# A change to a kernel

A Trainium2 kernel in raw Bass for eight cores. Each change is traced through the code before it is run; then its result is given, and at the end why.

## The inputs

From the reference program:

~~~python
kernel_name = 'mk_adaln_d1_jaxref_1024_f83685'
def setup_inputs(seed: int = 0):
    np.random.seed(seed)
    _w = jnp.asarray
    def _L0_attn_setup():
        import jax, jax.numpy as jnp
        import numpy as np
        B, S, D_IN = (4, 2048, 1024)
        D_Q = D_K = D_V = 1024
        key = jax.random.key(seed)
        ks = jax.random.split(key, 6)
        s = lambda d: 1.0 / np.sqrt(d)
        return {'x': jax.random.normal(ks[0], (B, S, D_IN), dtype=jnp.float32), 'Wk': jax.random.normal(ks[1], (D_K, D_IN), dtype=jnp.float32) * s(D_IN), 'Wq': jax.random.normal(ks[2], (D_Q, D_IN), dtype=jnp.float32) * s(D_IN), 'Wv': jax.random.normal(ks[3], (D_V, D_IN), dtype=jnp.float32) * s(D_IN), 'Wa': jax.random.normal(ks[4], (D_Q, D_K), dtype=jnp.float32) * s(D_K), 'Wb': jax.random.normal(ks[5], (D_V, D_V), dtype=jnp.float32) * s(D_V)}
    _L0_attn_in = _L0_attn_setup()
    def _L0_ffn_setup():
        import jax, jax.numpy as jnp
        import numpy as np
        BITS = 8
        LORA_RANK = 16
        LORA_ALPHA = 32
        SCALING = LORA_ALPHA / LORA_RANK
        def fake_quant_weight(w, bits=BITS):
            qmax = 2.0 ** (bits - 1) - 1
            scale = jnp.max(jnp.abs(w)) / qmax
            wq = jnp.clip(jnp.round(w / scale), -qmax - 1, qmax) * scale
            return w + jax.lax.stop_gradient(wq - w)
        def qat_lora_linear(x, W, b, A, B):
            Wq = fake_quant_weight(W)
            base = jnp.einsum('bsi,oi->bso', x, Wq) + b
            lora = jnp.einsum('bsr,or->bso', jnp.einsum('bsi,ri->bsr', x, A), B)
            return base + SCALING * lora
        key = jax.random.key(seed)
        ks = jax.random.split(key, 9)
        d, f = (1024, 4096)
        s_in = 1.0 / np.sqrt(d)
        s_ff = 1.0 / np.sqrt(f)
        return {'hidden_states': jax.random.normal(ks[0], (4, 2048, d), jnp.float32), 'W_fc': jax.random.normal(ks[1], (f, d), jnp.float32) * s_in, 'b_fc': jnp.zeros((f,), jnp.float32), 'A_fc': jax.random.normal(ks[2], (LORA_RANK, d), jnp.float32) * s_in, 'B_fc': jnp.zeros((f, LORA_RANK), jnp.float32), 'W_proj': jax.random.normal(ks[3], (d, f), jnp.float32) * s_ff, 'b_proj': jnp.zeros((d,), jnp.float32), 'A_proj': jax.random.normal(ks[4], (LORA_RANK, f), jnp.float32) * s_ff, 'B_proj': jnp.zeros((d, LORA_RANK), jnp.float32)}
    _L0_ffn_in = _L0_ffn_setup()
    _L0_c = _w((lambda *s: np.random.randn(*s).astype(np.float32) * 0.05)(4, 1024))
    _L0_wmod = _w((lambda *s: np.random.randn(*s).astype(np.float32) * 0.05)(1024, 6 * 1024) * (1024 ** -0.5))
    _d = {
        "L0_attn_x": _L0_attn_in["x"],
        "L0_attn_Wk": _L0_attn_in["Wk"],
        "L0_attn_Wq": _L0_attn_in["Wq"],
        "L0_attn_Wv": _L0_attn_in["Wv"],
        "L0_attn_Wa": _L0_attn_in["Wa"],
        "L0_attn_Wb": _L0_attn_in["Wb"],
        "L0_ffn_W_fc": _L0_ffn_in["W_fc"],
        "L0_ffn_b_fc": _L0_ffn_in["b_fc"],
        "L0_ffn_A_fc": _L0_ffn_in["A_fc"],
        "L0_ffn_B_fc": _L0_ffn_in["B_fc"],
        "L0_ffn_W_proj": _L0_ffn_in["W_proj"],
        "L0_ffn_b_proj": _L0_ffn_in["b_proj"],
        "L0_ffn_A_proj": _L0_ffn_in["A_proj"],
        "L0_ffn_B_proj": _L0_ffn_in["B_proj"],
        "L0_c": _L0_c,
        "L0_wmod": _L0_wmod,
    }
    _x0 = _d["L0_attn_x"]
    _d["L0_attn_x"] = jax.random.normal(jax.random.fold_in(jax.random.key(seed), 1), (4, 4096, 1024), dtype=_x0.dtype)
    del _x0
    return _d
~~~

## The kernel

This version passes the check below. Parts that the changes do not touch are left out, as marked.

~~~python
import numpy as np
import ml_dtypes
import concourse.bass as bass
import concourse.mybir as mybir
from concourse.bass_utils import run_bass_kernel_spmd
from concourse.alu_op_type import AluOpType as OP
from contextlib import ExitStack
F32 = mybir.dt.float32
BF16 = mybir.dt.bfloat16
I8 = mybir.dt.int8
AF = mybir.ActivationFunctionType
AX = mybir.AxisListType
S, OWN, D, FF, R = 4096, 2048, 1024, 4096, 16
NCH = 8
NQT = 16
NKT = 32
MAGIC = 12582912.0
SEG = ("sa", "ca", "ga", "sb", "cb", "gb")
SEG_COL = {"sa": 0, "ca": 1, "ga": 2, "sb": 3, "cb": 4, "gb": 5}
MACS = [4, 4, 4, 4, 4, 4, 4, 4] + [0] * 8
AMAX_A = [0, 0, 4, 4, 4, 4, 4, 4, 4] + [0] * 7
AMAX_B = [0, 0, 3, 3, 3, 3, 3, 3, 4] + [0] * 7
AMAX_C = [0, 0, 2, 2, 2, 2, 2, 2, 2] + [0] * 7
QUANT_A = [0] * 10 + [5, 5, 5, 5, 5, 5]
QUANT_B = [0] * 9 + [7, 5, 5, 5, 5, 5, 2]
I_FIN = 9
N_EARLY = 6
NQO = 8
LOADS = []
FREED = []
SLOT = []
RING0 = (0, 1, 2, 3, 10, 11, 12, 13, 4, 5, 6, 7)
RING1 = (4, 5, 6, 7, 0, 1, 2, 3)
def _stage(kind, k, sem, count, slot):
    LOADS.append((kind, k))
    FREED.append((sem, count))
    SLOT.append(slot)
def _wm(k, slot):
    _stage("wm", k, "mac", k + 1, slot)
def _x(k, slot):
    _stage("x", k, "xnp" if k % 2 else "xn", k // 2 + 1, slot)
# ... lines 42 to 54 left out
N_X = len(LOADS)
# ... lines 56 to 61 left out
N_START = len(LOADS)
RING = (0, 1, 2, 3, 8, 9)
_n = {"wm": 24, "am": 0, "qz": 0}
def _fill(kind, count):
    for _ in range(count):
        k = _n[kind]
        sem = {"wm": "mac", "am": "amx", "qz": "qz2"}[kind]
        _stage(kind, k, sem, k + 1, RING[(len(LOADS) - N_START) % 6])
        _n[kind] = k + 1
N_IT, N_FRONT = [], []
# ... lines 72 to 81 left out
PLACE = {what: n for n, what in enumerate(LOADS)}
BEFORE, USES = [], []
# ... lines 84 to 87 left out
SEMS = (
# ... lines 89 to 94 left out
    "trA", "trB", "tAe", "tBe", "pv", "ahv", "aht", "ahe", "op", "x1v", "ln2",
    "xr", "xr15", "x1t", "x1s0", "x1s1", "x1s2", "x1s3",
    "gmx", "gcp", "amx", "amr", "amst", "amg", "fin", "lora", "qz1", "qz2",
    "qf0", "qf1", "qf2", "qf3", "qf4", "qf5", "qf6", "qf7", "qp0", "qp1", "qp2", "qp3", "qp4", "qp5", "qp6", "qp7",
    "std2", "rs2", "wf0", "wf1", "wf2", "wf3", "wf4", "wf5", "wf6", "wf7",
    "wp0", "wp1", "wp2", "wp3", "gbl", "gbs", "fx0", "fx1", "fx2", "fx3", "fxn", "ftr", "fh2",
    "l1mm", "l1e", "fc", "gelu", "l2mm", "l2e", "pj", "pjm", "rl0", "rl1", "radd",
    "outv", "outd0", "outd1",
)
def build():
    nc = bass.Bass("TRN2", target_bir_lowering=False, dynamic_dma_scratch_size=4096)
    def dram(name, shape, dt, kind):
        return nc.dram_tensor(name, shape, dt, kind=kind).ap()
    def din(name, shape, dt=F32):
        return dram(name, shape, dt, "ExternalInput")
    x_in = din("x_in", [S, D])
    ccol_in = din("ccol_in", [128, 8])
    wmod_in = din("wmod_in", [D, 6 * D])
    wk_in = din("wk_in", [D, D])
    wq_in = din("wq_in", [D, D])
    wv_in = din("wv_in", [8, 128, 1024])
    wa_in = din("wa_in", [D, D])
    wbT_in = din("wbT_in", [D, D])
    wfcT_in = din("wfcT_in", [D, FF])
    wpjT_in = din("wpjT_in", [FF, D])
    bfc_in = din("bfc_in", [128, 32])
    bpj_in = din("bpj_in", [1, D])
    lora_in = din("lora_in", [4, 128, 1024])
    idb_in = din("idb_in", [128, 128], BF16)
    out_hbm = dram("out", [OWN, D], F32, "ExternalOutput")
    x1_hbm = dram("x1_sc", [OWN, D], F32, "Internal")
    q_hbm = dram("q_sc", [NQT, 128, D], BF16, "Internal")
    wfq_hbm = dram("wfq_sc", [D, FF], I8, "Internal")
    wpq_hbm = dram("wpq_sc", [FF, D], I8, "Internal")
    gb_hbm = dram("gb_sc", [1, D], F32, "Internal")
    am_hbm = dram("am_sc", [128, 2], F32, "Internal")
    es = ExitStack()
    def sb(name, cols, dt=F32):
        return es.enter_context(nc.sbuf_tensor(name, [128, cols], dt))
    KF = sb("KF", 32768, BF16)
    VT = sb("VT", 32768, BF16)
    R2 = sb("R2", 8192, BF16)
    R1 = sb("R1", 8192, BF16)
    R3 = sb("R3", 8192, BF16)
    ST = sb("ST", 4096)
    XR = sb("XR", 1024)
    MA = sb("MA", 2048)
    BC = sb("BC", 2304)
    QS = sb("QS", 2048, BF16)
    idb = sb("idb", 128, BF16)
    ones = sb("ones", 128)
    epsc = sb("epsc", 1)
    ccol = sb("ccol", 8)
    scol = sb("scol", 8)
    sab = sb("sab", 8, BF16)
    qadd = sb("qadd", 8)
    bfc = sb("bfc", 32)
    cols = {n: sb(n + "_col", 8) for n in ("sa", "ca", "sb", "cb")}
    bst = sb("bst", 24)
    mv = sb("mv", 64)
    std1 = sb("std1", 32)
    rstd1 = sb("rstd1", 32)
    nmr1 = sb("nmr1", 32)
    mv2 = sb("mv2", 32)
    std2 = sb("std2", 16)
    rstd2 = sb("rstd2", 16)
    mcol = sb("mcol", 16)
    lcol = sb("lcol", 16)
    amt = sb("amt", 64)
    amr = sb("amr", 2)
    amg = sb("amg", 2)
    inv = sb("inv", 2)
    inv2 = sb("inv2", 2)
    qsc = sb("qsc", 2)
    def stg(n):
        t = SLOT[n]
        if t < 4:
            return ST[:, t * 1024:(t + 1) * 1024]
        if t < 8:
            return R2[:, (t - 4) * 2048:(t - 3) * 2048].bitcast(F32)
        if t < 10:
            return R3[:, (t - 8) * 2048:(t - 7) * 2048].bitcast(F32)
        return VT[:, 8192 + (t - 10) * 2048:8192 + (t - 9) * 2048].bitcast(F32)
# ... lines 178 to 180 left out
    m_sb, wvb = R1[:], R1[:]
    alphaA, alphaB, alphaT = R2[:, 0:2048], R2[:, 2048:4096], R2[:, 4096:8192]
    acc = [MA[:, 0:1024], MA[:, 1024:2048]]
    ga_bc = BC[:, 0:1024]
    amb = MA[:, 1536:1792]
    ah = BC[:, 1024:1536].bitcast(BF16)
    ahT = BC[:, 1536:2048].bitcast(BF16)
    qout = [MA[:, j * 256:(j + 1) * 256].bitcast(I8) for j in range(4)] + [
        R3[:, 4096 + j * 512:4096 + (j + 1) * 512].bitcast(I8) for j in range(4)]
    afc = BC[:, 0:512].bitcast(BF16)
    bfcB = BC[:, 512:1024].bitcast(BF16)
    apj = BC[:, 2048:2304].bitcast(BF16)
    bpjB = MA[:, 1024:1536].bitcast(BF16)
    l1 = MA[:, 1536:1792].bitcast(BF16)
    l2 = MA[:, 1792:2048].bitcast(BF16)
    hid_tiles = [R2, R1]
    gbs_bc, gbb_bc = ST[:, 2048:3072], ST[:, 3072:4096]
    res = [MA[:, 0:1024], XR[:]]
    tmp = BC[:, 1024:1536]
    def hid(oc):
        return hid_tiles[oc // 16][:, (oc % 16) * 512:(oc % 16 + 1) * 512]
    def q_bank(n):
        return n % 4 if n < 24 else 4 + n % 2
    def res_rows(t):
        return MA[:, 0:1024] if t == 15 else XR[:]
    def head_bank(t):
        return BTA if t == 14 else BTB
    def proj_bank(t):
        return 0 if t == 14 else BO
    def fx_tile(kt):
        if kt in (2, 3):
            return R3[:, kt * 2048:(kt + 1) * 2048].bitcast(F32)
        return ST[:, (kt % 2) * 1024:(kt % 2 + 1) * 1024]
    def fx_sem(kt):
        return "fx%d" % (kt if kt < 4 else kt % 2)
    def ff_bank(kt):
        return 2 + kt % 2 if kt < 4 else BTA + kt % 2
    def tokens_after(n):
        if n < 8:
            return 8 + n // 2 if n % 2 == 1 else None
        return n + 4 if n < 24 else None
    def qblock(b):
        return R3[:, (b % 2) * 4096:(b % 2 + 1) * 4096]
    def h2(tb):
        return R3[:, (tb % 2) * 4096:(tb % 2 + 1) * 4096]
    def kf(half, ic, t0, n):
        o = half * 16384 + ic * 2048 + t0
        return KF[:, o:o + n]
    def kf_tile(kt):
        half, t0 = kt // 16, (kt % 16) * 128
        return KF[:, half * 16384:(half + 1) * 16384].rearrange(
            "p (i t) -> p i t", i=8)[:, :, t0:t0 + 128]
    PS = es.enter_context(nc.psum_tensor("PS", [128, 4096], F32))
    def bank(b):
        return PS[:, b * 512:(b + 1) * 512]
    def bankT(b):
        return PS[:, b * 512:(b + 1) * 512].bitcast(BF16)
    pE = PS[:, 0:2048]
    pO = PS[:, 2048:3072]
    BO, BTA, BTB = 4, 6, 7
    COL_BANK = {0: 4, 1: 5, 3: 7, 4: 7}
    sm = {n: es.enter_context(nc.semaphore("s_" + n)) for n in SEMS}
    def st_wait(e, n):
        e.wait_ge(sm["st%d" % SLOT[n]], 16 * USES[n])
    def seg_src(k):
        seg, kc = SEG[k // 8], k % 8
        c0 = SEG_COL[seg] * 1024
        return wmod_in[kc * 128:(kc + 1) * 128, c0:c0 + 1024]
    def w_src(k):
        if k < 32:
            ic, fq = k // 4, k % 4
            return wfcT_in[ic * 128:(ic + 1) * 128, fq * 1024:(fq + 1) * 1024]
        return wpjT_in[(k - 32) * 128:(k - 31) * 128, :]
    def w_dst(k):
        if k < 32:
            ic, fq = k // 4, k % 4
            return wfq_hbm[ic * 128:(ic + 1) * 128, fq * 1024:(fq + 1) * 1024]
        return wpq_hbm[(k - 32) * 128:(k - 31) * 128, :]
    def src_of(kind, k):
        if kind == "wm":
            return seg_src(k)
        if kind == "x":
            return x_in[k * 128:(k + 1) * 128, :]
        if kind in ("am", "qz"):
            return w_src(k)
        if kind == "wv":
            return wv_in[k]
        w = {"wa": wa_in, "wq": wq_in, "wk": wk_in, "wb": wbT_in}[kind]
        return w[k * 128:(k + 1) * 128, :]
    def qstore_sem(k):
        return "q%s%d" % ("f" if k < 32 else "p", k % NQO)
    def qstore_count(k):
        return sum(1 for j in range(0 if k < 32 else 32, k + 1) if j % NQO == k % NQO)
    def all_stored(e, ks):
        for j in range(NQO):
            e.wait_ge(sm[qstore_sem(max(k for k in ks if k % NQO == j))],
                      16 * qstore_count(max(k for k in ks if k % NQO == j)))
    with nc.Block() as blk:
        @blk.sync
        def _(e):
            e.dma_start(out=ccol[:], in_=ccol_in).then_inc(sm["ld0"], 16)
            e.dma_start(out=idb[:], in_=idb_in).then_inc(sm["ld0"], 16)
            e.dma_start(out=bfc[:], in_=bfc_in).then_inc(sm["ld0"], 16)
            def load(n):
                if BEFORE[n] is not None:
                    e.wait_ge(sm[FREED[BEFORE[n]][0]], FREED[BEFORE[n]][1])
                if SLOT[n] in (8, 9) and BEFORE[n] is None:
                    e.wait_ge(sm["vmm"], 16)
                e.dma_start(out=stg(n), in_=src_of(*LOADS[n])
                            ).then_inc(sm["st%d" % SLOT[n]], 16)
# ... lines 291 to 311 left out
            def fx_load(kt):
                if kt >= 4:
                    e.wait_ge(sm["fxn"], kt - 3 if kt < 6 else kt - 1)
                e.dma_start(out=fx_tile(kt), in_=x1_hbm[kt * 128:(kt + 1) * 128, :]
                            ).then_inc(sm[fx_sem(kt)], 16)
# ... lines 317 to 348 left out
        def _(e):
            e.memset(ones[:], 1.0)
            e.memset(epsc[:], 1e-5).then_inc(sm["kset"], 1)
            def cast(kind, c, dst):
                n = PLACE[(kind, c)]
                st_wait(e, n)
                e.tensor_copy(out=dst[:, c * 1024:(c + 1) * 1024], in_=stg(n)
                              ).then_inc(sm[kind], 1)
# ... lines 357 to 367 left out
            def quant_store(k):
                e.wait_ge(sm["qz2"], k + 1)
                e.dma_start(out=w_dst(k), in_=qout[k % NQO]).then_inc(sm[qstore_sem(k)], 16)
            qk = 0
            for i in range(NQT + 1):
# ... lines 373 to 376 left out
                if i == 10:
                    e.wait_ge(sm["gbst"], 16)
                    e.dma_start(out=afc, in_=lora_in[0]).then_inc(sm["lora"], 16)
                if i == 11:
                    e.dma_start(out=bfcB, in_=lora_in[1]).then_inc(sm["lora"], 16)
# ... lines 382 to 391 left out
                if i == I_FIN:
# ... lines 393 to 395 left out
                    e.dma_start(out=amb, in_=am_hbm.rearrange("p m -> (p m)")[None, :]
                                .to_broadcast([128, 256])).then_inc(sm["amg"], 16)
                if i == NQT:
                    all_stored(e, range(64))
# ... lines 400 to 423 left out
            for kt in range(16):
                s = kt % 2
                e.wait_ge(sm["rl%d" % s], 16 * (kt // 2 + 1))
                e.tensor_tensor(out=res[s], in0=res[s], in1=gbb_bc, op=OP.add
                                ).then_inc(sm["radd"], 1)
                if kt >= 1:
                    e.wait_ge(sm["outv"], 2 * kt)
# ... lines 431 to 439 left out
        def _(e):
            def mac(k):
# ... lines 442 to 444 left out
                if kc == 0:
# ... lines 446 to 449 left out
                    e.tensor_scalar(out=acc[seg % 2], in0=stg(n), scalar1=scol[:, 0:1],
                                    scalar2=None, op0=OP.mult).then_inc(sm["mac"], 1)
                else:
                    e.wait_ge(sm["mac"], k)
# ... lines 454 to 456 left out
            def col_evict(seg):
                e.wait_ge(sm["mpe"], seg + 1)
                e.tensor_scalar(out=cols[SEG[seg]][:], in0=bank(COL_BANK[seg])[:, 0:8],
                                scalar1=1.0 if SEG[seg] in ("ca", "cb") else 0.0,
                                scalar2=None, op0=OP.add).then_inc(sm["mev"], 1)
            def gate_evict(seg, nself):
                e.wait_ge(sm["gcp"], nself)
                e.scalar_tensor_tensor(out=acc[seg % 2], in0=ga_bc, scalar=-1.0, in1=ga_bc,
                                       op0=OP.mult, op1=OP.max).then_inc(sm["gmx"], 1)
                e.tensor_scalar(out=ga_bc, in0=ga_bc, scalar1=0.0, scalar2=2.0, op0=OP.is_ge,
                                op1=OP.mult)
                e.wait_ge(sm["gmx"], 2 * nself - 1)
                e.tensor_scalar(out=acc[seg % 2], in0=acc[seg % 2], scalar1=0.25, scalar2=None, op0=OP.max
                                ).then_inc(sm["gmx"], 1)
                e.wait_ge(sm["gmx"], 2 * nself)
                e.scalar_tensor_tensor(out=ga_bc, in0=ga_bc, scalar=-1.0, in1=acc[seg % 2],
                                       op0=OP.add, op1=OP.mult).then_inc(sm["mev"], 1)
            def ln_stats(k):
                n = PLACE[("x", k)]
                st_wait(e, n)
                o = (k % 2) * 12
                e.bn_stats(out=bst[:, o:o + 6], in_=stg(n)[:, 0:512])
                e.bn_stats(out=bst[:, o + 6:o + 12], in_=stg(n)[:, 512:1024]
                           ).then_inc(sm["bns"], 1)
                e.wait_ge(sm["bns"], k + 1)
                e.bn_aggr(out=mv[:, 2 * k:2 * k + 2], in_=bst[:, o:o + 12]).then_inc(sm["lnv"], 1)
            def ln_apply(k):
                n = PLACE[("x", k)]
                e.wait_ge(sm["lstd"], k + 1)
                e.reciprocal(out=rstd1[:, k:k + 1], in_=std1[:, k:k + 1]).then_inc(sm["rstd"], 1)
                e.wait_ge(sm["rstd"], k + 1)
                if k % 2 == 1:
# ... lines 489 to 499 left out
            def query_weight():
                e.wait_ge(sm["cmm"], 1)
                e.wait_ge(sm["mev"], 2)
                for ic in range(8):
                    e.tensor_scalar(out=m_sb[:, ic * 1024:(ic + 1) * 1024],
                                    in0=m_sb[:, ic * 1024:(ic + 1) * 1024],
                                    scalar1=cols["ca"][:, ic:ic + 1], scalar2=None, op0=OP.mult
                                    ).then_inc(sm["msc"], 1)
                e.tensor_tensor(out=qadd[:], in0=bank(4)[:, 0:8], in1=cols["ca"][:], op=OP.mult
                                ).then_inc(sm["qad"], 1)
# ... lines 510 to 531 left out
            def amax(k):
                n = PLACE[("am", k)]
                st_wait(e, n)
                e.tensor_reduce(out=amt[:, k:k + 1], in_=stg(n), axis=AX.X, op=OP.max,
                                apply_absolute_value=True).then_inc(sm["amx"], 1)
            def quant1(k):
                n = PLACE[("qz", k)]
                st_wait(e, n)
                e.tensor_scalar(out=stg(n), in0=stg(n), scalar1=inv[:, k // 32:k // 32 + 1],
                                scalar2=MAGIC, op0=OP.mult, op1=OP.add).then_inc(sm["qz1"], 1)
            def scales():
                e.wait_ge(sm["amx"], 64)
                for m in range(2):
                    e.tensor_reduce(out=amr[:, m:m + 1], in_=amt[:, m * 32:(m + 1) * 32],
                                    axis=AX.X, op=OP.max).then_inc(sm["amr"], 1)
            def scales2():
                e.wait_ge(sm["amg"], 16)
                e.tensor_reduce(out=amg[:], in_=amb.rearrange("p (q m) -> p m q", m=2),
                                axis=AX.X, op=OP.max).then_inc(sm["fin"], 1)
                e.wait_ge(sm["fin"], 1)
                e.reciprocal(out=inv2[:], in_=amg[:]).then_inc(sm["fin"], 1)
                e.tensor_scalar(out=qsc[:], in0=amg[:], scalar1=1.0 / 127.0, scalar2=None,
                                op0=OP.mult).then_inc(sm["fin"], 1)
# ... lines 555 to 560 left out
            def head_scale(t):
                e.wait_ge(sm["aht"], t + 1)
                for ic in range(8):
                    i_ = e.tensor_scalar(out=ahT[:, ic * 128:(ic + 1) * 128],
                                         in0=bankT(head_bank(t))[:, ic * 128:(ic + 1) * 128],
                                         scalar1=cols["ca"][:, ic:ic + 1],
                                         scalar2=cols["sa"][:, ic:ic + 1],
                                         op0=OP.mult, op1=OP.add)
                i_.then_inc(sm["ahe"], 1)
            def residual(t):
                rows = res_rows(t)
                if t == 15:
                    e.wait_ge(sm["xr15"], 16)
                else:
                    e.wait_ge(sm["xr"], 16 * (t + 1))
                for vc in range(2):
                    e.wait_ge(sm["op"], 2 * t + vc + 1)
                    e.tensor_tensor(out=rows[:, vc * 512:(vc + 1) * 512],
                                    in0=bank(proj_bank(t) + vc),
                                    in1=rows[:, vc * 512:(vc + 1) * 512], op=OP.add
                                    ).then_inc(sm["x1v"], 1)
                e.wait_ge(sm["x1v"], 2 * t + 2)
                e.bn_stats(out=bst[:, 0:6], in_=rows[:, 0:512])
                e.bn_stats(out=bst[:, 6:12], in_=rows[:, 512:1024]).then_inc(sm["bns"], 1)
                e.wait_ge(sm["bns"], 33 + t)
                e.bn_aggr(out=mv2[:, 2 * t:2 * t + 2], in_=bst[:, 0:12]).then_inc(sm["ln2"], 1)
            def sums(t):
                c, m = (t % 2) * 8, (t % 2) * 8
                e.wait_ge(sm["expB"], t + 1)
                e.scalar_tensor_tensor(out=lcol[:, c + 2:c + 3], in0=lcol[:, c:c + 1],
                                       scalar=mcol[:, m + 4:m + 5], in1=lcol[:, c + 1:c + 2],
                                       op0=OP.mult, op1=OP.add).then_inc(sm["linv"], 1)
                e.wait_ge(sm["linv"], 2 * t + 1)
                e.reciprocal(out=lcol[:, c + 3:c + 4], in_=lcol[:, c + 2:c + 3]
                             ).then_inc(sm["linv"], 1)
            def evict_a(i, g):
                b_ = BTB if i == NQT - 1 and g == 1 else BTA
                e.wait_ge(sm["trA"], 2 * i + g + 1)
                e.tensor_copy(out=alphaT[:, g * 1024:(g + 1) * 1024], in_=bankT(b_)
                              ).then_inc(sm["tAe"], 1)
            def ff_norm(kt):
                e.wait_ge(sm[fx_sem(kt)], 16 if kt < 4 else 16 * (kt // 2))
                if kt >= 2:
                    e.wait_ge(sm["ftr"], kt - 1)
                e.tensor_scalar(out=QS[:, (kt % 2) * 1024:(kt % 2 + 1) * 1024],
                                in0=fx_tile(kt),
                                scalar1=mv2[:, 2 * kt:2 * kt + 1], scalar2=rstd2[:, kt:kt + 1],
                                op0=OP.subtract, op1=OP.mult).then_inc(sm["fxn"], 1)
            def ff_evict(kt):
                tb, tt = kt // 4, kt % 4
                e.wait_ge(sm["ftr"], kt + 1)
                if tb == 0 and tt == 0:
                    e.wait_ge(sm["qz2"], 64)
                if tb >= 2 and tt == 0:
                    e.wait_ge(sm["fc"], 32 * (tb - 1))
                for ic in range(8):
                    o = ic * 512 + tt * 128
                    i_ = e.tensor_scalar(out=h2(tb)[:, o:o + 128],
                                         in0=bankT(ff_bank(kt))[:, ic * 128:(ic + 1) * 128],
                                         scalar1=cols["cb"][:, ic:ic + 1],
                                         scalar2=cols["sb"][:, ic:ic + 1],
                                         op0=OP.mult, op1=OP.add)
                i_.then_inc(sm["fh2"], 1)
            def ff_l1(tb):
                e.wait_ge(sm["l1mm"], tb + 1)
                e.tensor_scalar(out=l1, in0=bank(BTA), scalar1=inv2[:, 0:1], scalar2=None,
                                op0=OP.mult).then_inc(sm["l1e"], 1)
            mk, ak, qk = 16, 0, 0
            for i in range(NQT):
                m = (i % 2) * 8
                if i >= 1:
                    sums(i - 1)
# ... lines 633 to 668 left out
                e.tensor_reduce(out=mcol[:, m + 2:m + 3], in_=pE, axis=AX.X, op=OP.max,
                                negate=True).then_inc(sm["nm"], 1)
                e.wait_ge(sm["nm"], 3 * i + 1)
                e.tensor_tensor(out=mcol[:, m + 1:m + 2], in0=mcol[:, m:m + 1],
# ... lines 673 to 677 left out
                e.tensor_scalar(out=alphaA, in0=alphaA, scalar1=mcol[:, m + 4:m + 5],
                                scalar2=None, op0=OP.mult).then_inc(sm["resc"], 1)
                if i == 1:
                    for g in range(16):
# ... lines 682 to 707 left out
            ff_norm(2)
            ff_evict(1)
            ff_norm(3)
            residual(14)
            ff_evict(2)
            ff_evict(3)
            ff_l1(0)
            head_scale(15)
            residual(15)
            e.wait_ge(sm["gbl"], 32)
            e.tensor_tensor(out=gbb_bc, in0=gbs_bc, in1=gbb_bc, op=OP.mult).then_inc(sm["gbs"], 1)
            e.wait_ge(sm["gbs"], 1)
            e.tensor_scalar(out=gbs_bc, in0=gbs_bc, scalar1=qsc[:, 1:2], scalar2=None,
                            op0=OP.mult).then_inc(sm["gbs"], 1)
            e.wait_ge(sm["std2"], 2)
# ... lines 723 to 726 left out
            for tb in range(4):
                e.wait_ge(sm["l2mm"], 4 * (tb + 1))
                if tb > 0:
                    e.wait_ge(sm["pj"], 8 * tb)
                for j in range(4):
                    e.tensor_scalar(out=l2[32 * j:32 * j + 16, :],
                                    in0=bank(0)[32 * j:32 * j + 16, :],
                                    scalar1=inv2[32 * j:32 * j + 16, 1:2], scalar2=None,
                                    op0=OP.mult).then_inc(sm["l2e"], 1)
                if tb < 3:
                    ff_norm(4 * tb + 4)
                for tt in range(4):
                    kt = tb * 4 + tt
                    for vc in range(2):
                        e.wait_ge(sm["pj"], 2 * kt + vc + 1)
                        if kt * 2 + vc > 0:
                            e.wait_ge(sm["outv"], 2 * kt + vc)
                        e.tensor_tensor(out=tmp, in0=bank(BO + vc),
                                        in1=gbs_bc[:, vc * 512:(vc + 1) * 512], op=OP.mult
                                        ).then_inc(sm["pjm"], 1)
                        e.wait_ge(sm["pjm"], 2 * kt + vc + 1)
                        e.wait_ge(sm["radd"], kt + 1)
                        e.tensor_tensor(out=res[kt % 2][:, vc * 512:(vc + 1) * 512], in0=tmp,
                                        in1=res[kt % 2][:, vc * 512:(vc + 1) * 512], op=OP.add
                                        ).then_inc(sm["outv"], 1)
                        if tb < 3 and vc == 0 and tt < 3:
                            ff_evict(kt + 4)
                            ff_norm(kt + 5)
                        if tb < 3 and vc == 1 and tt == 2:
                            ff_evict(kt + 5)
                        if tb < 3 and vc == 0 and tt == 3:
                            ff_l1(tb + 1)
        @blk.scalar
        def _(e):
            e.wait_ge(sm["ld0"], 48)
            e.activation(out=scol[:], in_=ccol[:], func=AF.Silu).then_inc(sm["silu"], 1)
            def cast(kind, c, dst):
                n = PLACE[(kind, c)]
                st_wait(e, n)
                e.activation(out=dst[:, c * 1024:(c + 1) * 1024], in_=stg(n), func=AF.Copy
                             ).then_inc(sm[kind], 1)
            def std_dev(k):
                e.wait_ge(sm["lnv"], k + 1)
                e.activation(out=std1[:, k:k + 1], in_=mv[:, 2 * k + 1:2 * k + 2], func=AF.Sqrt,
                             bias=epsc[:, 0:1]).then_inc(sm["lstd"], 1)
            def keys(k):
                e.wait_ge(sm["xtr"], k + 1)
                if k == 16:
                    e.wait_ge(sm["mmm"], 16)
                e.activation(out=kf_tile(k),
                             in_=bankT(BTA + k % 2).rearrange("p (i t) -> p i t", i=8),
                             func=AF.Copy).then_inc(sm["kfe"], 1)
            def ln_apply(k):
                n = PLACE[("x", k)]
                st_wait(e, n)
                e.wait_ge(sm["nmean"], k // 2 + 1)
                if k == 17:
                    e.wait_ge(sm["t2mm"], 16)
                e.activation(out=VT[:, k * 1024:(k + 1) * 1024], in_=stg(n), func=AF.Identity,
                             scale=rstd1[:, k:k + 1], bias=nmr1[:, k:k + 1]
                             ).then_inc(sm["xnp"], 1)
            def queries(n):
                b, oc = n // 8, n % 8
                e.wait_ge(sm["qmm"], n + 1)
                if b >= 2 and oc == 0:
                    e.wait_ge(sm["qb%d" % (b - 2)], 16 * 4)
                if n == 0:
                    e.wait_ge(sm["qad"], 1)
                e.activation(out=qblock(b).rearrange("p (a o q) -> p a o q", a=4, o=8)[:, :, oc, :],
                             in_=bank(q_bank(n)).rearrange("p (a q) -> p a q", a=4),
                             func=AF.Identity, scale=cols["ca"][:, oc:oc + 1],
                             bias=qadd[:, oc:oc + 1]).then_inc(sm["qev"], 1)
            def query_store(b):
                e.wait_ge(sm["qev"], 8 * (b + 1))
                for a in range(4):
                    e.dma_start(out=q_hbm[4 * b + a], in_=qblock(b)[:, a * 1024:(a + 1) * 1024]
                                ).then_inc(sm["qb%d" % b], 16)
            def fold1(g):
                e.wait_ge(sm["t2mm"], g + 1)
                e.activation(out=t2_sb[:, g * 512:(g + 1) * 512], in_=bank(g % 8), func=AF.Copy
                             ).then_inc(sm["t2a"], 1)
            def fold2(g):
                e.wait_ge(sm["mmm"], g + 1)
                e.activation(out=m_sb[:, g * 512:(g + 1) * 512], in_=bank(g % 6), func=AF.Copy
                             ).then_inc(sm["ma"], 1)
# ... lines 812 to 839 left out
            def next_tokens(k):
                if k + 3 < 32:
                    std_dev(k + 3)
                if k + 2 < 32 and k % 2 == 1:
                    ln_apply(k + 2)
                keys(k)
# ... lines 846 to 855 left out
            def evict_b(i, g):
                e.wait_ge(sm["trB"], 2 * i + g + 1)
                o = 2048 + g * 1024
                b_ = BTB if i == NQT - 1 and g == 1 else BTA
                e.activation(out=alphaT[:, o:o + 1024], in_=bankT(b_), func=AF.Copy
                             ).then_inc(sm["tBe"], 1)
            def gate_copy(k):
                if k == 6:
                    e.wait_ge(sm["vev"], 16)
                e.wait_ge(sm["mpe"], k)
                e.activation(out=ga_bc, in_=pO, func=AF.Copy).then_inc(sm["gcp"], 1)
            def quant2(k):
                e.wait_ge(sm["qz1"], k + 1)
                if k >= NQO:
                    e.wait_ge(sm[qstore_sem(k - NQO)], 16 * qstore_count(k - NQO))
                if k == 0:
                    e.wait_ge(sm["mev"], 6)
                e.activation(out=qout[k % NQO], in_=stg(PLACE[("qz", k)]), func=AF.Copy,
                             bias=-MAGIC).then_inc(sm["qz2"], 1)
            def heads(i):
                c = (i % 2) * 8
                e.wait_ge(sm["pv"], i + 1)
                e.wait_ge(sm["linv"], 2 * i + 2)
                if i >= 1:
                    e.wait_ge(sm["aht"], i)
                e.activation(out=ah, in_=pO, func=AF.Copy, scale=lcol[:, c + 3:c + 4]
                             ).then_inc(sm["ahv"], 1)
# ... lines 883 to 935 left out
            for tb in range(4):
                for oc in range(32):
                    e.wait_ge(sm["fc"], tb * 32 + oc + 1)
                    if tb == 0 and oc == 0:
                        e.wait_ge(sm["pv"], 16)
                    if tb == 0 and oc == 16:
                        e.wait_ge(sm["op"], 32)
                    if tb > 0 and oc == 0:
                        e.wait_ge(sm["pj"], 8 * tb)
                    e.activation(out=hid(oc), in_=bank(oc % 8), func=AF.Gelu,
                                 bias=bfc[:, oc:oc + 1], scale=qsc[:, 0:1]
                                 ).then_inc(sm["gelu"], 1)
                if tb == 0:
                    e.wait_ge(sm["ln2"], 16)
# ... lines 950 to 952 left out
        def _(e):
            def mm(out, lhsT, rhs, k, n):
                return e.matmul(out=out, lhsT=lhsT, rhs=rhs, start=(k == 0), stop=(k == n - 1))
            def t2(g, c):
                kc, h = g // 2, g % 2
                return mm(bank(g % 8), wa_sb[:, c * 1024 + kc * 128:c * 1024 + (kc + 1) * 128],
                          wq_sb[:, c * 1024 + h * 512:c * 1024 + (h + 1) * 512], c, 8)
# ... lines 960 to 971 left out
            def tokens(k):
                e.wait_ge(sm["xnp" if k % 2 else "xn"], k // 2 + 1)
                if k == 0:
                    e.wait_ge(sm["ld0"], 48)
                if k >= 2:
                    e.wait_ge(sm["kfe"], k - 1)
                for ic in range(8):
                    i_ = e.transpose(out=bankT(BTA + k % 2)[:, ic * 128:(ic + 1) * 128],
                                     in_=VT[:, k * 1024 + ic * 128:k * 1024 + (ic + 1) * 128],
                                     identity=idb[:])
                i_.then_inc(sm["xtr"], 1)
            e.wait_ge(sm["wk"], 8)
            e.wait_ge(sm["t2a"], 16)
            for g in range(16):
                ic, h = g // 2, g % 2
                if g >= 6:
                    e.wait_ge(sm["ma"], g - 5)
                for kc in range(8):
                    i_ = mm(bank(g % 6),
                            t2_sb[:, kc * 1024 + ic * 128:kc * 1024 + (ic + 1) * 128],
                            wk_sb[:, kc * 1024 + h * 512:kc * 1024 + (h + 1) * 512], kc, 8)
# ... lines 993 to 995 left out
            def mod_cols(seg):
                e.wait_ge(sm["mac"], 8 * (seg + 1))
                for ic in range(8):
                    i_ = e.matmul(out=bank(COL_BANK[seg])[:, ic:ic + 1],
                                  lhsT=acc[seg % 2][:, ic * 128:(ic + 1) * 128],
                                  rhs=ones[:, 0:1], start=True, stop=True)
                i_.then_inc(sm["mpe"], 1)
            def mod_gate(seg):
                e.wait_ge(sm["mac"], 8 * (seg + 1))
                for h in range(2):
                    i_ = e.matmul(out=bank(BO + h), lhsT=ones[:],
                                  rhs=acc[seg % 2][:, h * 512:(h + 1) * 512],
                                  start=True, stop=True)
                i_.then_inc(sm["mpe"], 1)
            def vfold(ic):
                for h in range(2):
                    b_ = (6, 7, 4, 5)[(2 * ic + h) % 4]
                    for c in range(8):
                        i_ = mm(bank(b_),
                                wv_sb[:, ic * 1024 + c * 128:ic * 1024 + (c + 1) * 128],
                                wb_sb[:, c * 1024 + h * 512:c * 1024 + (h + 1) * 512], c, 8)
                    i_.then_inc(sm["vmm"], 1)
# ... lines 1018 to 1031 left out
            def query_shift():
                e.wait_ge(sm["ma"], 16)
                e.wait_ge(sm["sab"], 1)
                for oc in range(8):
                    for ic in range(8):
                        i_ = mm(bank(4)[:, oc:oc + 1],
                                m_sb[:, ic * 1024 + oc * 128:ic * 1024 + (oc + 1) * 128],
                                sab[:, ic:ic + 1], ic, 8)
                i_.then_inc(sm["cmm"], 1)
# ... lines 1041 to 1054 left out
            def scores(i, half, part):
                p = i % 2
                for oc in (2 * part, 2 * part + 1):
                    for jb in range(4):
                        i_ = mm(bank(jb), QS[:, p * 1024 + oc * 128:p * 1024 + (oc + 1) * 128],
                                kf(half, oc, jb * 512, 512), oc, 8)
                if part == 3:
                    i_.then_inc(sm["sB" if half else "sA"], 1)
            def flip(alpha, g, sem, b_=BTA):
                for j in range(8):
                    jb = g * 8 + j
                    i_ = e.transpose(out=bankT(b_)[:, j * 128:(j + 1) * 128],
                                     in_=alpha[:, jb * 128:(jb + 1) * 128], identity=idb[:])
                i_.then_inc(sm[sem], 1)
            def values(i, j0, j1):
                for jc in range(j0, j1):
                    for vc in range(2):
                        i_ = mm(bank(BO + vc), alphaT[:, jc * 128:(jc + 1) * 128],
                                VT[:, jc * 1024 + vc * 512:jc * 1024 + (vc + 1) * 512], jc, 32)
                if j1 == 32:
                    i_.then_inc(sm["pv"], 1)
            def heads_t(t):
                e.wait_ge(sm["ahv"], t + 1)
                for ic in range(8):
                    i_ = e.transpose(out=bankT(head_bank(t))[:, ic * 128:(ic + 1) * 128],
                                     in_=ah[:, ic * 128:(ic + 1) * 128], identity=idb[:])
                i_.then_inc(sm["aht"], 1)
            def out_proj(t):
                e.wait_ge(sm["ahe"], t + 1)
                for vc in range(2):
                    for ic in range(8):
                        i_ = mm(bank(proj_bank(t) + vc), ahT[:, ic * 128:(ic + 1) * 128],
                                wvb[:, ic * 1024 + vc * 512:ic * 1024 + (vc + 1) * 512], ic, 8)
                    i_.then_inc(sm["op"], 1)
# ... lines 1089 to 1166 left out
            def ff_tokens(kt):
                e.wait_ge(sm["fxn"], kt + 1)
                if kt >= 2:
                    e.wait_ge(sm["fh2"], kt - 1)
                for ic in range(8):
                    i_ = e.transpose(out=bankT(ff_bank(kt))[:, ic * 128:(ic + 1) * 128],
                                     in_=QS[:, (kt % 2) * 1024 + ic * 128:
                                            (kt % 2) * 1024 + (ic + 1) * 128], identity=idb[:])
                i_.then_inc(sm["ftr"], 1)
            def ff_l1(tb):
                e.wait_ge(sm["fh2"], 4 * (tb + 1))
                if tb == 0:
                    e.wait_ge(sm["lora"], 64)
                for ic in range(8):
                    i_ = mm(bank(BTA), afc[:, ic * 128:(ic + 1) * 128],
                            h2(tb)[:, ic * 512:(ic + 1) * 512], ic, 8)
                i_.then_inc(sm["l1mm"], 1)
            def ff_group(tb, G):
                n0 = tb * 32 + G * 4
                e.wait_ge(sm["l1e"], tb + 1)
                if G >= 2:
                    e.wait_ge(sm["gelu"], n0 - 4)
                elif tb > 0 and G == 0:
                    e.wait_ge(sm["gelu"], n0)
                    e.wait_ge(sm["l2e"], 4 * tb)
                elif tb > 0:
                    e.wait_ge(sm["pjm"], 8 * tb)
                if tb == 0:
                    e.wait_ge(sm["wf%d" % G], 16)
                for j in range(4):
                    e.matmul(out=bank((G * 4 + j) % 8),
                             lhsT=bfcB[32 * j:32 * (j + 1), G * 128:(G + 1) * 128],
                             rhs=l1[32 * j:32 * (j + 1), :], start=True, stop=False)
                for j in range(4):
                    oc = G * 4 + j
                    if tb == 0 and G == 0 and j == 1:
                        heads_t(15)
                    if tb == 0 and G == 0 and j == 3:
                        out_proj(15)
                    for ic in range(8):
                        o = ic * 4096 + oc * 128
                        i_ = e.matmul(out=bank(oc % 8), lhsT=KF[:, o:o + 128],
                                      rhs=h2(tb)[:, ic * 512:(ic + 1) * 512],
                                      start=False, stop=(ic == 7))
                    i_.then_inc(sm["fc"], 1)
            e.wait_ge(sm["tAe"], 31)
            e.wait_ge(sm["expB"], 16)
# ... lines 1214 to 1221 left out
            heads_t(14)
            values(15, 4, 12)
            out_proj(14)
            ff_tokens(2)
            values(15, 12, 16)
            ff_tokens(3)
            e.wait_ge(sm["tBe"], 32)
            values(15, 16, 28)
            ff_l1(0)
            values(15, 28, 32)
            e.wait_ge(sm["x1v"], 30)
            ff_group(0, 0)
            e.wait_ge(sm["x1v"], 32)
            for G in range(1, 8):
                ff_group(0, G)
            for tb in range(4):
                for hc in range(32):
                    e.wait_ge(sm["gelu"], tb * 32 + max(hc + 1, 25))
                    j = hc % 4
                    i_ = e.matmul(out=bank(0)[32 * j:32 * j + 16, :],
                                  lhsT=apj[:, hc * 16:(hc + 1) * 16], rhs=hid(hc),
                                  start=(hc < 4), stop=(hc >= 28))
                    if hc >= 28:
                        i_.then_inc(sm["l2mm"], 1)
                for tt in range(4):
                    kt = tb * 4 + tt
                    for vc in range(2):
                        if kt > 0:
                            e.wait_ge(sm["pjm"], 2 * (kt - 1) + vc + 1)
                        for hc in range(32):
                            if tb == 0 and tt == 0 and vc == 0 and hc % 8 == 0:
                                e.wait_ge(sm["wp%d" % (hc // 8)], 16)
                            o = hc * 1024 + vc * 512
                            e.matmul(out=bank(BO + vc), lhsT=hid(hc)[:, tt * 128:(tt + 1) * 128],
                                     rhs=VT[:, o:o + 512], start=(hc == 0), stop=False)
                        if tt == 0 and vc == 0:
                            e.wait_ge(sm["l2e"], 4 * (tb + 1))
                        e.matmul(out=bank(BO + vc), lhsT=l2[:, tt * 128:(tt + 1) * 128],
                                 rhs=bpjB[:, vc * 512:(vc + 1) * 512],
                                 start=False, stop=True).then_inc(sm["pj"], 1)
                        if tb < 3 and vc == 0 and tt < 3:
                            ff_tokens(kt + 4)
                        if tb < 3 and vc == 1 and tt == 2:
                            ff_tokens(kt + 5)
                        if tb < 3 and vc == 0 and tt == 3:
                            ff_l1(tb + 1)
                if tb < 3:
# ... lines 1269 to 1271 left out
_NC_CACHE = {}
def _get_nc():
    if "nc" not in _NC_CACHE:
        _NC_CACHE["nc"] = build()
    return _NC_CACHE["nc"]
def kernel(L0_attn_x, L0_attn_Wk, L0_attn_Wq, L0_attn_Wv, L0_attn_Wa, L0_attn_Wb,
           L0_ffn_W_fc, L0_ffn_b_fc, L0_ffn_A_fc, L0_ffn_B_fc, L0_ffn_W_proj,
           L0_ffn_b_proj, L0_ffn_A_proj, L0_ffn_B_proj, L0_c, L0_wmod):
    def f32(a):
        return np.ascontiguousarray(np.asarray(a, dtype=np.float32))
# ... lines 1282 to 1287 left out
        for ic in range(8):
# ... lines 1289 to 1294 left out
    for hc in range(32):
# ... lines 1296 to 1298 left out
    common = {
        "wmod_in": f32(L0_wmod),
        "wk_in": f32(L0_attn_Wk),
        "wq_in": f32(L0_attn_Wq),
        "wv_in": f32(np.asarray(L0_attn_Wv).reshape(8, 128, 8, 128).transpose(2, 1, 0, 3)
                     .reshape(8, 128, 1024)),
        "wa_in": f32(L0_attn_Wa),
        "wbT_in": f32(np.asarray(L0_attn_Wb).T),
        "wfcT_in": f32(np.asarray(L0_ffn_W_fc).T),
        "wpjT_in": f32(np.asarray(L0_ffn_W_proj).T),
        "bfc_in": f32(np.asarray(L0_ffn_b_fc).reshape(32, 128).T),
        "bpj_in": f32(np.asarray(L0_ffn_b_proj).reshape(1, D)),
        "lora_in": lora,
        "idb_in": np.eye(128, dtype=ml_dtypes.bfloat16),
    }
    in_maps = []
    for c in range(8):
        b, hf = c // 2, c % 2
        xb = x[b]
        m = dict(common)
        m["x_in"] = np.ascontiguousarray(np.concatenate(
            [xb[hf * OWN:(hf + 1) * OWN], xb[(1 - hf) * OWN:(2 - hf) * OWN]], axis=0))
        m["ccol_in"] = np.ascontiguousarray(c_all[b].reshape(8, 128).T)
        in_maps.append(m)
    nc = _get_nc()
# ... lines 1324 to 1330 left out
~~~

## The check

Each version is built for the chip and then run in the instruction-level simulator with its race detector on. The run must end, and the outputs must be finite and agree with the reference within bounds. A version can fail by a data race, a semaphore race, a deadlock, NaN or inf, wrong values, a read of memory that it has not written, or a refusal by the build. The simulator fills memory that was never written with NaN and refuses most reads of bytes that still belong to an earlier tile. The race detector takes semaphore waits and drains, with what follows from them, as order. Queue order serves between TensorE's matmuls and transposes, except in the row-tile case below; on another engine it does not order a compute instruction's write after an earlier compute instruction's read, whatever the distance. It also counts as data races, when nothing orders them, two engines on one PSUM bank and 32-partition quadrant, reads included; two matmuls from different row tiles of one tiling mode into one bank and quadrant; and two Pool instructions in which different Q7 cores both read or both write the same 16 partitions, the cores being counted from each operand's start partition. A wait on an engine's compute instruction covers its earlier compute instructions. Most reads of SBUF or PSUM bytes last written under another tensor's name are refused, padding included.

## Change 1, to the kernel above

~~~diff
--- before.py
+++ after.py
@@ -98,7 +98,7 @@
     "qf0", "qf1", "qf2", "qf3", "qf4", "qf5", "qf6", "qf7", "qp0", "qp1", "qp2", "qp3", "qp4", "qp5", "qp6", "qp7",
     "std2", "rs2", "wf0", "wf1", "wf2", "wf3", "wf4", "wf5", "wf6", "wf7",
     "wp0", "wp1", "wp2", "wp3", "gbl", "gbs", "fx0", "fx1", "fx2", "fx3", "fxn", "ftr", "fh2",
-    "l1mm", "l1e", "fc", "gelu", "l2mm", "l2e", "pj", "pjm", "rl0", "rl1", "radd",
+    "l1mm", "l1p", "l1s", "l1e", "fc", "gelu", "l2mm", "l2e", "pj", "pjm", "rl0", "rl1", "radd",
     "outv", "outd0", "outd1",
 )
 def build():
@@ -120,7 +120,7 @@
     bfc_in = din("bfc_in", [128, 32])
     bpj_in = din("bpj_in", [1, D])
     lora_in = din("lora_in", [4, 128, 1024])
-    idb_in = din("idb_in", [128, 128], BF16)
+    idb_in = din("idb_in", [128, 256], BF16)
     out_hbm = dram("out", [OWN, D], F32, "ExternalOutput")
     x1_hbm = dram("x1_sc", [OWN, D], F32, "Internal")
     q_hbm = dram("q_sc", [NQT, 128, D], BF16, "Internal")
@@ -141,13 +141,13 @@
     MA = sb("MA", 2048)
     BC = sb("BC", 2304)
     QS = sb("QS", 2048, BF16)
-    idb = sb("idb", 128, BF16)
+    idbs = sb("idb", 256, BF16)
     ones = sb("ones", 128)
     epsc = sb("epsc", 1)
     ccol = sb("ccol", 8)
     scol = sb("scol", 8)
     sab = sb("sab", 8, BF16)
-    qadd = sb("qadd", 8)
+    qadd = ccol
     bfc = sb("bfc", 32)
     cols = {n: sb(n + "_col", 8) for n in ("sa", "ca", "sb", "cb")}
     bst = sb("bst", 24)
@@ -187,6 +187,8 @@
     ahT = BC[:, 1536:2048].bitcast(BF16)
     qout = [MA[:, j * 256:(j + 1) * 256].bitcast(I8) for j in range(4)] + [
         R3[:, 4096 + j * 512:4096 + (j + 1) * 512].bitcast(I8) for j in range(4)]
+    idb, fold4 = idbs[:, 0:128], idbs[:, 128:256]
+    l1p = [R2[:, 0:512]] + [BC[:, 1536:1792].bitcast(BF16)] * 3
     afc = BC[:, 0:512].bitcast(BF16)
     bfcB = BC[:, 512:1024].bitcast(BF16)
     apj = BC[:, 2048:2304].bitcast(BF16)
@@ -279,7 +281,7 @@
         @blk.sync
         def _(e):
             e.dma_start(out=ccol[:], in_=ccol_in).then_inc(sm["ld0"], 16)
-            e.dma_start(out=idb[:], in_=idb_in).then_inc(sm["ld0"], 16)
+            e.dma_start(out=idbs[:], in_=idb_in).then_inc(sm["ld0"], 16)
             e.dma_start(out=bfc[:], in_=bfc_in).then_inc(sm["ld0"], 16)
             def load(n):
                 if BEFORE[n] is not None:
@@ -621,9 +623,14 @@
                                          scalar2=cols["sb"][:, ic:ic + 1],
                                          op0=OP.mult, op1=OP.add)
                 i_.then_inc(sm["fh2"], 1)
+            def ff_l1_parts(tb):
+                e.wait_ge(sm["l1mm"], 4 * (tb + 1))
+                if tb >= 1:
+                    e.wait_ge(sm["l1s"], tb)
+                e.tensor_copy(out=l1p[tb], in_=bank(BTA)).then_inc(sm["l1p"], 1)
             def ff_l1(tb):
-                e.wait_ge(sm["l1mm"], tb + 1)
-                e.tensor_scalar(out=l1, in0=bank(BTA), scalar1=inv2[:, 0:1], scalar2=None,
+                e.wait_ge(sm["l1s"], tb + 1)
+                e.tensor_scalar(out=l1, in0=bank(BTB), scalar1=inv2[:, 0:1], scalar2=None,
                                 op0=OP.mult).then_inc(sm["l1e"], 1)
             mk, ak, qk = 16, 0, 0
             for i in range(NQT):
@@ -711,6 +718,7 @@
             residual(14)
             ff_evict(2)
             ff_evict(3)
+            ff_l1_parts(0)
             ff_l1(0)
             head_scale(15)
             residual(15)
@@ -755,6 +763,7 @@
                         if tb < 3 and vc == 1 and tt == 2:
                             ff_evict(kt + 5)
                         if tb < 3 and vc == 0 and tt == 3:
+                            ff_l1_parts(tb + 1)
                             ff_l1(tb + 1)
         @blk.scalar
         def _(e):
@@ -978,7 +987,7 @@
                 for ic in range(8):
                     i_ = e.transpose(out=bankT(BTA + k % 2)[:, ic * 128:(ic + 1) * 128],
                                      in_=VT[:, k * 1024 + ic * 128:k * 1024 + (ic + 1) * 128],
-                                     identity=idb[:])
+                                     identity=idb)
                 i_.then_inc(sm["xtr"], 1)
             e.wait_ge(sm["wk"], 8)
             e.wait_ge(sm["t2a"], 16)
@@ -1064,7 +1073,7 @@
                 for j in range(8):
                     jb = g * 8 + j
                     i_ = e.transpose(out=bankT(b_)[:, j * 128:(j + 1) * 128],
-                                     in_=alpha[:, jb * 128:(jb + 1) * 128], identity=idb[:])
+                                     in_=alpha[:, jb * 128:(jb + 1) * 128], identity=idb)
                 i_.then_inc(sm[sem], 1)
             def values(i, j0, j1):
                 for jc in range(j0, j1):
@@ -1077,7 +1086,7 @@
                 e.wait_ge(sm["ahv"], t + 1)
                 for ic in range(8):
                     i_ = e.transpose(out=bankT(head_bank(t))[:, ic * 128:(ic + 1) * 128],
-                                     in_=ah[:, ic * 128:(ic + 1) * 128], identity=idb[:])
+                                     in_=ah[:, ic * 128:(ic + 1) * 128], identity=idb)
                 i_.then_inc(sm["aht"], 1)
             def out_proj(t):
                 e.wait_ge(sm["ahe"], t + 1)
@@ -1171,16 +1180,25 @@
                 for ic in range(8):
                     i_ = e.transpose(out=bankT(ff_bank(kt))[:, ic * 128:(ic + 1) * 128],
                                      in_=QS[:, (kt % 2) * 1024 + ic * 128:
-                                            (kt % 2) * 1024 + (ic + 1) * 128], identity=idb[:])
+                                            (kt % 2) * 1024 + (ic + 1) * 128], identity=idb)
                 i_.then_inc(sm["ftr"], 1)
             def ff_l1(tb):
                 e.wait_ge(sm["fh2"], 4 * (tb + 1))
                 if tb == 0:
                     e.wait_ge(sm["lora"], 64)
-                for ic in range(8):
-                    i_ = mm(bank(BTA), afc[:, ic * 128:(ic + 1) * 128],
-                            h2(tb)[:, ic * 512:(ic + 1) * 512], ic, 8)
-                i_.then_inc(sm["l1mm"], 1)
+                for h in range(2):
+                    for j in range(4):
+                        ic = 2 * j + h
+                        i_ = e.matmul(out=bank(BTA)[32 * j:32 * (j + 1), :],
+                                      lhsT=afc[:, ic * 128 + 32 * j:ic * 128 + 32 * (j + 1)],
+                                      rhs=h2(tb)[:, ic * 512:(ic + 1) * 512],
+                                      start=(h == 0), stop=(h == 1))
+                        if h == 1:
+                            i_.then_inc(sm["l1mm"], 1)
+            def ff_l1_sum(tb):
+                e.wait_ge(sm["l1p"], tb + 1)
+                e.matmul(out=bank(BTB), lhsT=fold4, rhs=l1p[tb], start=True, stop=True
+                         ).then_inc(sm["l1s"], 1)
             def ff_group(tb, G):
                 n0 = tb * 32 + G * 4
                 e.wait_ge(sm["l1e"], tb + 1)
@@ -1226,9 +1244,11 @@
             values(15, 12, 16)
             ff_tokens(3)
             e.wait_ge(sm["tBe"], 32)
-            values(15, 16, 28)
+            values(15, 16, 26)
             ff_l1(0)
-            values(15, 28, 32)
+            values(15, 26, 31)
+            ff_l1_sum(0)
+            values(15, 31, 32)
             e.wait_ge(sm["x1v"], 30)
             ff_group(0, 0)
             e.wait_ge(sm["x1v"], 32)
@@ -1254,6 +1274,8 @@
                             o = hc * 1024 + vc * 512
                             e.matmul(out=bank(BO + vc), lhsT=hid(hc)[:, tt * 128:(tt + 1) * 128],
                                      rhs=VT[:, o:o + 512], start=(hc == 0), stop=False)
+                            if tb < 3 and tt == 3 and vc == 1 and hc == 15:
+                                ff_l1_sum(tb + 1)
                         if tt == 0 and vc == 0:
                             e.wait_ge(sm["l2e"], 4 * (tb + 1))
                         e.matmul(out=bank(BO + vc), lhsT=l2[:, tt * 128:(tt + 1) * 128],
@@ -1309,7 +1331,8 @@
         "bfc_in": f32(np.asarray(L0_ffn_b_fc).reshape(32, 128).T),
         "bpj_in": f32(np.asarray(L0_ffn_b_proj).reshape(1, D)),
         "lora_in": lora,
-        "idb_in": np.eye(128, dtype=ml_dtypes.bfloat16),
+        "idb_in": np.concatenate([np.eye(128), np.kron(np.ones((4, 4)), np.eye(32))], axis=1
+                                 ).astype(ml_dtypes.bfloat16),
     }
     in_maps = []
     for c in range(8):
~~~

### Trace

1. Hunks in order.
 - SEMS gains `l1p` and `l1s`.
 - `idb_in` becomes [128, 256], and SBUF tensor "idb" doubles as `idbs`.
 - `qadd = ccol` replaces a tensor.
 - `idb` and `fold4` are column slices of `idbs`. `l1p` lists R2[:, 0:512], then BC[:, 1536:1792] as bf16 three times.
 - The idb load targets `idbs`.
 - Vector gains `ff_l1_parts` (reads bank 6). `ff_l1` now reads bank 7 and waits on `l1s`. Both are called at tb=0 and at tt=3, vc=0.
 - `identity=idb[:]` becomes `idb`.
 - TensorE `ff_l1` issues 8 matmuls on four column tiles of bank 6, with four `l1mm` increments. `ff_l1_sum` writes bank 7.
 - `values(15, ...)` is split 16-26, 26-31, 31-32, and the sum is inserted at hc=15 of tt=3, vc=1.
 - The host builds eye plus kron.

2. Space. Large tensors in bytes per partition: KF and VT 131072; R1, R2, R3, ST 65536; XR 4096; MA 8192; BC 9216; QS 4096; idbs 512; ones 512. Sum 223232. The small ones: epsc 4, ccol 32, scol 32, sab 16, bfc 128, cols 128, bst 96, mv 256, three LN columns 384, mv2 128, std2 and rstd2 128, mcol 64, lcol 64, amt 256, five 2-column tensors 40, sum 1756. Total 224988. The limit is 229376 minus the 4096 scratch, 225280. Rounding each small tensor up to 32 bytes adds 164, giving 225152, which still fits. Rounding to 64 would put even the passing version over, so it is not in use. Net growth is 224 bytes, and it fits by this sum. Builder-held bytes are not printed, a small remaining doubt.

3. Does `qadd = ccol` overwrite ccol before its reader is done? The only printed reader is ScalarE's `e.activation(out=scol[:], in_=ccol[:], func=AF.Silu).then_inc(sm["silu"], 1)`. The write to qadd is in `query_weight`, on Vector, after `e.wait_ge(sm["mev"], 2)`. That count follows `mpe`, which follows `mac` 8 and more, and those macs read `scol`. The start of `mac` (446-449) is left out, but the scol read there needs silu complete in the passing code. Vector therefore knows the activation finished. The ACT reader `queries` waits `qad` 1. Both tensors are 8 fp32 columns, and the name is ccol for writer and reader.

4. Is `fold4` written before use? The one DMA to `idbs[:]` raises `ld0`; TensorE waits `ld0` 48 in `tokens(0)`. Shapes agree at 128x256 bf16. A left-out `idb[:]` would slice an AP fully, which is harmless.

5. Arithmetic. Part j sums ic = 2j (h=0) and 2j+1 (h=1): j=0 gives 0,1; j=3 gives 6,7. All eight appear once. lhsT is `afc` columns ic*128+32j, 32 wide, so row 32j+r is a quarter of the contraction. Are the four column blocks of afc copies? The host packing is left out, but `ff_group` contracts `l1[32*j:32*(j+1)]` with bfcB block j for chunk 4G+j, each needing the whole rank, so blocks must be copies. `np.kron(np.ones((4, 4)), np.eye(32))` gives out[m] as the sum of rows p with p mod 32 = m mod 32, in all 128 rows. That is the old l1. The bf16 partials round slightly, and B_fc is zero in the inputs. Values hold.

6. Accumulation flags. Each `start=(h == 0)` clears bank 6 in the quadrants written. By the Trainium skill's PSUM page the zero region is bank by quadrant, so j=1 does not clear j=0's bits. Operands start at partition 0 with K=128, so there is one row tile; different column tiles may share a bank. Output starts 0/32/64/96 are legal, and the l2 matmuls use the same four.

7. Counts. `l1mm` gets 4 per tb, from h=1 only, and Vector waits 4, 8, 12, 16. The TensorE page states matmuls complete in program order, so the fourth increment covers all eight. `l1p` and `l1s` rise by one per tb: `ff_l1_sum(tb)` waits tb+1 and `ff_l1` waits tb+1. No stale met count appears.

8. tb=0, bank hazards. Bank 6 earlier: heads_t(14), read by head_scale(14); `out_proj(14)` waits `ahe` 15 before. `evict_b(15,0)` also reads bank 6; TensorE's `e.wait_ge(sm["tBe"], 32)` precedes ff_l1(0). Bank 7 earlier: evict_b(15,1), closed by the same wait; evict_a(15,1) on Vector precedes ff_l1_parts(0), whose `l1p` 1 the sum waits for. After: heads_t(15) writes bank 7 inside ff_group(0,0), after `e.wait_ge(sm["l1e"], tb + 1)`, so Vector's read of bank 7 is done. ff_group(0,1), banks 4-7, comes later still.

9. Does l1p[0] in R2[:, 0:512] collide? That is the first quarter of alphaA and also hid(0). The last alphaA readers are the i=15 flips; Vector waited `trA` 32 in evict_a(15,1) before the copy. The next writer is ScalarE's Gelu for oc=0, which waits `fc` 1. That fc matmul is behind the sum on TensorE in completion order, so the read is finished. Alpha's exponential writes precede the flips. Ordered.

10. l1p[1..3] at BC 1536:1792 lie in ahT (1536:2048), beside tmp (1024:1536) and apj (2048:2304), no overlap. Last reader of ahT is out_proj(15), before any `pj`; Vector waited pj 7 at tb=0, tt=3, vc=0. Reuse: tb=2 waits `l1s` 2, which is sum(1) finished. tb=3 waits 3.

11. Waiting cycle at tb=0? TensorE ff_l1(0) waits fh2 4 and lora. Vector's ff_evict(3) needs ftr 4, issued earlier. Vector's residual(14) needs op 30, from out_proj(14), earlier. Vector then copies on l1mm 4, raising l1p; TensorE, after values 26..30, passes the sum; Vector's ff_l1 follows. `pv` still increments once, at j1 == 32, and the jc values 0..31 each appear once.

12. Middle trip, tb=1, kt=7. TensorE: vc=0 ends with pj 15, then ff_l1(2) waits fh2 12; Vector gave that at tt=2, vc=1 via ff_evict(11). Vector then handles pj 15, needs radd 8 and outv, then copies bank 6, raising l1p 3. TensorE vc=1 waits pjm 14, runs hc 0..15, and the sum waits l1p 3. Vector's path to it needs no pj 16. Then l1s 3, l1e 3, and Vector waits pj 16. No cycle. tb=2 does the same for the last sum(3); tb=3 has none.

13. Banks in that trip. Bank 6 and 7 token transposes are evicted under fh2 12; Gelu reads of 6 and 7 ended before hc=31's wait. The sum lands in bank 7 while the open chain is in bank 5, so no bits are disturbed. ff_group(2,0) waits l1e 3 before bias matmuls, hence before banks 6 and 7 are rewritten. l1 in MA is rewritten after l1s, behind the previous tb's bias matmuls.

14. Operand legality: Vector reads one PSUM input and writes bf16 to SBUF; the matmul is bf16 by bf16, 512 columns in one bank. Two more semaphores leave the printed part at 85 names; six lines are left out, so the semaphores likely still suffice.

15. Weighing. No fault found. The riskiest access is l1p[0] in R2, closed by evict_a's `trA` 32 and by Gelu's `fc` wait. Slight doubt rests on the 292 bytes of spare SBUF. The forecast is a pass.

Verdict before the run: it passes the check (chance of passing: 91 in 100).

### Result

The version was refused by the build.

~~~text
AssertionError: ran out of SBUF while allocating tensor qsc (dt.float32[128, 2]); need 8B, have 24B (base=229320, top=229344)
  line 1346, in kernel: nc = _get_nc()
  line 1297, in _get_nc: _NC_CACHE["nc"] = build()
  line 168, in build: qsc = sb("qsc", 2)
  line 133, in sb: return es.enter_context(nc.sbuf_tensor(name, [128, cols], dt))
~~~

## Trying a fix

The build stops at `qsc = sb("qsc", 2)`: 8 B wanted, 24 B left from base 229320 to top 229344. Base is 8 B past 229312, a multiple of 32, so with starts rounded up to 32 the tensor would begin at 229344 and end 8 B above top. The printed tensors before `qsc`, so rounded, give 225096; the 4096 scratch makes 229192, so another 128 B are held below base and 32 B above top (229376 - 229344), which step 2 left as a doubt. The change set it off: `idbs` adds 256 B, `qadd = ccol` frees only 32. A repair must supply one 32 B slot. `inv` fills 8 B of its own, so `qsc` can be its columns 2 to 3; sharing bytes with a dead tensor would need ordering too.

~~~diff
--- before.py
+++ after.py
@@ -164,7 +164,7 @@
     amr = sb("amr", 2)
     amg = sb("amg", 2)
-    inv = sb("inv", 2)
+    invq = sb("inv", 4)
+    inv, qsc = invq[:, 0:2], invq[:, 2:4]
     inv2 = sb("inv2", 2)
-    qsc = sb("qsc", 2)
     def stg(n):
         t = SLOT[n]
~~~

The wider `inv` takes 16 B of the same 32 B slot, so the last tensor, `inv2`, still ends at 229320, under 229344. `inv` and `qsc` keep separate bytes, shapes and dtype, so no order between readers and writers changes. New risks are `[:]` on a slice, as in `qsc[:]` and likely in left-out lines, and a runtime fault that the refusal hid. Steps 5 to 13 argue against the latter; a pass is likely. Chance of passing: 88 in 100.

The patched version passed the check.

The run confirms that one freed 32-byte slot is enough and that no second fault was hidden behind the refusal; the patched version was not run on a chip. The patch cures the shortage, adds no ordering and gives up no part of the change. `amr`, `amg` and `inv2` are also 8-byte tensors, each with a slot of its own, and packing two of them would serve too. That the 128 bytes below the base are one reservation is not shown.

## Why change 1 failed

The deciding rule is that a kernel's SBUF tensors, each starting on a 32-byte multiple, share what the scratch and the builder's own reservations leave, here 225120 bytes. It follows from the refusal and the printed sizes. Before the change the tensors took 224928, so 192 bytes were spare. The change grows them by 224, which is 32 too many.

On a chip. The build refuses this version, so no program exists and nothing reaches a chip.

The trace in hindsight. Step 2 went wrong. It wrote "giving 225152, which still fits", taking 224 KiB less the scratch as the whole limit although it noted that "Builder-held bytes are not printed". The sum, the rounding and the 224-byte growth were right. The spare was 128 bytes by its own rounded total, and the builder holds 160.

That the starting kernel passed proves only that it fit, not that it had 224 bytes to spare. A margin smaller than the growth, with unknown reservations, called for a much lower chance than 91. The exact 160 bytes come only from the message or knowledge of the builder.

Step 15 then quoted "the 292 bytes of spare SBUF", the unrounded figure, although step 2 had reduced it to 128. Step 14 also miscounts the semaphores: the printed part of `SEMS` holds 83 names after the change, not 85, which changes nothing in its conclusion. The hazards that the remaining steps closed are also in the patched version, and it passed.

To carry over. When a change enlarges an SBUF tensor in a nearly full raw Bass kernel, sum the tensors with each start rounded up to 32 bytes and compare the spare with the growth. A spare of a hundred-odd bytes below the nominal limit is not evidence of a fit, since the builder here held 160 bytes beyond the scratch.
